# A change to a kernel

A Trainium2 kernel in raw Bass. Each change is traced through the code before it is run; then its result is given, and at the end why.

## The inputs

From the reference program:

~~~python
kernel_name = 'mk_gnn_preln_d1_gnn_r8_98e71b'
_drawn_inputs = setup_inputs
def setup_inputs(seed: int=0):
    np.random.seed(seed)
    _w = jnp.asarray
    def _rec_inputs():
        import jax
        import jax.numpy as jnp
        _gk = jax.random.key(seed)
        x = -0.0005121 + 1.001 * jax.random.normal(jax.random.fold_in(_gk, 1), (12500, 64), jnp.float32)
        _s = jax.random.randint(jax.random.fold_in(_gk, 2), (100000,), 0, 12500, jnp.int32)
        _d = jax.random.randint(jax.random.fold_in(_gk, 3), (100000,), 0, 12500, jnp.int32)
        _loop = jnp.arange(12500, dtype=jnp.int32)
        src = jnp.concatenate([_s, _d, _loop])
        dst = jnp.concatenate([_d, _s, _loop])
        _o = jnp.argsort(dst, stable=True)
        src = src[_o]
        dst = dst[_o]
        edge_weight1 = jax.random.uniform(jax.random.fold_in(_gk, 12), (212500, 1), jnp.float32, 0.0, 0.999999)
        return (x, src, dst, edge_weight1)
    x, src, dst, edge_weight1 = _rec_inputs()
    def _L0_gnn_setup():
        import jax, jax.numpy as jnp
        import numpy as np
        N_NODES = 6250
        N_EDGES = 100000
        NODE_NF = 64
        HIDDEN_NF = 128
        def _linear_params(key, fan_in, fan_out):
            kw, kb = jax.random.split(key)
            bound = 1.0 / np.sqrt(fan_in)
            W = jax.random.uniform(kw, (fan_in, fan_out), minval=-bound, maxval=bound, dtype=jnp.float32)
            b = jax.random.uniform(kb, (fan_out,), minval=-bound, maxval=bound, dtype=jnp.float32)
            return (W, b)
        key = jax.random.key(seed)
        ks = jax.random.split(key, 8)
        h = jax.random.normal(ks[0], (N_NODES, NODE_NF), dtype=jnp.float32)
        row = jax.random.randint(ks[1], (N_EDGES,), 0, N_NODES)
        col = jax.random.randint(ks[2], (N_EDGES,), 0, N_NODES)
        dist = jax.random.uniform(ks[3], (N_EDGES, 1), dtype=jnp.float32)
        eW1, eb1 = _linear_params(ks[4], 2 * NODE_NF + 1, HIDDEN_NF)
        eW2, eb2 = _linear_params(ks[5], HIDDEN_NF, HIDDEN_NF)
        nW1, nb1 = _linear_params(ks[6], HIDDEN_NF + NODE_NF, HIDDEN_NF)
        nW2, nb2 = _linear_params(ks[7], HIDDEN_NF, NODE_NF)
        return {'h': h, 'row': row, 'col': col, 'dist': dist, 'eW1': eW1, 'eb1': eb1, 'eW2': eW2, 'eb2': eb2, 'nW1': nW1, 'nb1': nb1, 'nW2': nW2, 'nb2': nb2}
    _L0_gnn_all = _L0_gnn_setup()
    _L0_gnn_in = {k: v for k, v in _L0_gnn_all.items() if k in ('eW1', 'eb1', 'eW2', 'eb2', 'nW1', 'nb1', 'nW2', 'nb2')}
    del _L0_gnn_all
    return {'x': x, 'src': src, 'dst': dst, 'edge_weight1': edge_weight1, 'L0_gnn_eW1': _L0_gnn_in['eW1'], 'L0_gnn_eb1': _L0_gnn_in['eb1'], 'L0_gnn_eW2': _L0_gnn_in['eW2'], 'L0_gnn_eb2': _L0_gnn_in['eb2'], 'L0_gnn_nW1': _L0_gnn_in['nW1'], 'L0_gnn_nb1': _L0_gnn_in['nb1'], 'L0_gnn_nW2': _L0_gnn_in['nW2'], 'L0_gnn_nb2': _L0_gnn_in['nb2']}
def setup_inputs(seed=0):
    import zlib
    import numpy as np
    out = dict(_drawn_inputs(seed))
    spreads = {}
    factors = {'edge_weight1': 43.543, 'L0_gnn_eb1': 2.706, 'L0_gnn_nb1': 4.602}
    for name, (base, spread) in spreads.items():
        noise = np.random.default_rng([zlib.crc32(name.encode()), seed]).standard_normal(out[name].shape)
        drawn = base * np.exp(spread * noise) if base else spread * noise
        out[name] = jnp.asarray(drawn.astype(out[name].dtype))
    for name, factor in factors.items():
        out[name] = (out[name] * factor).astype(out[name].dtype)
    return out
~~~

## The kernel

This version passes the check below. Parts that the changes do not touch are left out, as marked.

~~~python
import concourse.bass as bass
from concourse import mybir
from contextlib import ExitStack
N, NF, HF = 12500, 64, 128
E = 212500
P = 128
NB = (N + P - 1) // P
NPAD = NB * P
LAST = N - (NB - 1) * P
NBIN = NB + 1
C = 1664
LASTC = E - (P - 1) * C
GC = 4
SC = 32
NS = C // SC
LR = 2
R = 1 << LR
CHB = (SC * P + NBIN * (R - 1)) // (R * P) + 1
CH = CHB * P
CW = CHB * R
U = 4
NG = 469
# ... lines 23 to 28 stand in the diff
HC = SC // 2
def ge(eng, sem, val):
    if not isinstance(val, int) or val > 0:
        eng.wait_ge(sem, val)
def gnn(nc, x, src, dst, ew, eW1, eb1, eW2, eb2, nW1, nb1, nW2, nb2, out):
    fp32, bf16, i32, fp16 = mybir.dt.float32, mybir.dt.bfloat16, mybir.dt.int32, mybir.dt.float16
    ALU, ACT, AX = mybir.AluOpType, mybir.ActivationFunctionType, mybir.AxisListType
    ds = bass.ds
# ... lines 37 to 43 stand in the diff
        def sem(name):
            return ctx.enter_context(nc.semaphore(name))
        iof = sb("iof", [P, P], fp32)
        iob = sb("iob", [P, P], bf16)
        pidx = sb("pidx", [P, 1], fp32)
        identf = sb("identf", [P, P], fp32)
        identb = sb("identb", [P, P], bf16)
# ... lines 51 to 53 left out
        LD = sb("LD", [P, ND, P], bf16)
# ... lines 55 to 57 left out
        W1ab = sb("W1ab", [NF, 2, HF], fp32)
        c_bc = sb("c_bc", [P, HF], fp32)
        b2_bc = sb("b2_bc", [P, HF], fp32)
        msk = sb("msk", [P, 3], fp32)
        B2 = sb("B2", [P, U, HF], bf16)
        W2 = sb("W2", [HF, HF], fp32)
        eb1c = sb("eb1c", [HF, 1], fp32)
        nb1c = sb("nb1c", [HF, 1], fp32)
        nW1a = sb("nW1a", [NF, HF], fp32)
        nW1b = sb("nW1b", [HF, HF], fp32)
        nW2s = sb("nW2s", [HF, NF], fp32)
# ... lines 69 to 76 stand in the diff
            return BIG[:, a:a + n]
        VAL = part(0, 2 * C).rearrange("p (c w) -> p c w", w=2)
        SRC = part(2 * C, C).bitcast(i32)
        DST = part(3 * C, C).bitcast(i32)
        AO = [part(2 * C + k * GC * P, GC * P).rearrange("p (c a) -> p c a", a=P) for k in range(4)]
        o1 = 2 * C + 4 * GC * P
        BV = [part(o1 + k * 16 * CW, 16 * CW).rearrange("p (c v b) -> p c v b", v=2, b=CW) for k in range(2)]
        assert o1 + 32 * CW <= 4 * C
        o1 = 4 * C
        OHB = [part(o1 + k * 8 * CW, 8 * CW).rearrange("p (c b) -> p c b", b=CW) for k in range(2)]
        o1 += 16 * CW
        T32 = part(o1, C).bitcast(i32)
        AB = [part(o1 + k * GC * P, GC * P).rearrange("p (c a) -> p c a", a=P) for k in range(2)]
        o1 += 2 * GC * P
        OREC = o1
        REC = [part(o1 + k * CW * 4, CW * 4).bitcast(i32) for k in range(4)]
        o1 += 16 * CW
        HOT = SC * NBIN
        OHA = part(NPAD - HOT, HOT).bitcast(bf16)
        assert max(o1, 4 * C + 16 * CW + C) <= NPAD - HOT
        OHS = sb("OHS", [P, 2 * HOT], bf16)
        OH = [t.rearrange("p (u b r) -> p u b r", r=4, b=NBIN) for t in (OHA, OHS[:, :])]
        TWv = P3all[:, 0:2 * C].bitcast(fp32)
        BKN, LO = (P3all[:, a * C:(a + 1) * C] for a in (2, 3))
        NH = C // HC
        NQC = 4
        QC = C // NQC
        NF1 = NH // 8
        o1 = 4 * C
        HD = (NBIN + 15) // 16
        PLN = [P3all[:, o1 + j * (HD + 16) * QC:o1 + (j + 1) * (HD + 16) * QC] for j in range(2)]
        OA = [t[:, 0:HD * QC].rearrange("p (c h k) -> p c h k", h=HD, k=4) for t in PLN]
        OB = [t[:, HD * QC:].rearrange("p (l c) -> p l c", c=QC) for t in PLN]
# ... lines 110 to 116 left out
        CNT = scratch(HD, NH * 8).bitcast(fp16).rearrange("p (s l) -> p s l", l=16)
        SPREAD = scratch(HD, 8 * P).bitcast(fp16).rearrange("p (l b) -> p l b", b=P)
        PICK = scratch(4 * HD, 2 * HD).bitcast(fp16)[:, 0:4 * HD]
# ... lines 120 to 125 left out
        GA = sb("GA", [P, 4 * U * HF], fp32)
# ... lines 127 to 139 left out
        dd = ga([P, NS], fp32)
# ... lines 141 to 157 left out
        CB = 7
        NCH = NB // CB
# ... lines 160 to 164 left out
        b2s = XM[:, 0:3, :].rearrange("p a f -> p (a f)").bitcast(bf16).rearrange("p (q f) -> p q f", f=HF)
        b2r = SQ[:, 0:2, :].rearrange("p a f -> p (a f)")
        HT = [sb(f"HT{j}", [NF, CB * P], fp32) for j in range(2)]
        QS = [sb(f"QS{j}", [P, CB, HF], fp32) for j in range(2)]
        RS = [sb(f"RS{j}", [P, HF], fp32) for j in range(2)]
        RB = [sb(f"RB{k}", [P, U, 4], i32) for k in range(4)]
        G = [GA[:, k * HF:(k + 1) * HF] for k in range(4 * U)]
        OHb = [OHS[:, k * 512:(k + 1) * 512].rearrange("p (u a) -> p u a", a=P) for k in range(4)]
        OHT = [OHS[:, 2048 + k * 512:2048 + (k + 1) * 512] for k in range(2)]
# ... lines 174 to 177 left out
        F1 = E1 + E2
        IOJ = ED[:, 0:CH]
        IR = (NT + 15) // 16
        INI = ED[:, 3072:3072 + IR * 4].bitcast(i32)
        DCI = ED[:, CH:CH + NS * CHB].rearrange("p (s m) -> p s m", m=CHB)
        IOT = ED[:, 3584:3584 + NG]
        o1 = CH + NS * CHB
        MM = ED[:, o1:o1 + CH // 2].bitcast(bf16)
        MT = ED[:, o1 + CH // 2:o1 + CH // 2 + 256].bitcast(bf16)
# ... lines 187 to 193 stand in the diff
        s_x = [sem(f"s_x{j}") for j in range(2)]
# ... lines 195 to 203 stand in the diff
            return nc.values_load_multi_w_load_instructions(
                BT[0:1, ds(g * U, U)], engines=[engine], min_val=0, max_val=(NB - 1) * P,
                skip_runtime_bounds_check_because="BT is clipped to them when it is made")[1]
        block = ctx.enter_context(nc.Block())
        NU = 2 * SC // GC
        NR = NS // 2 * NU
# ... lines 210 to 215 left out
        when = {x: n for n, x in enumerate(x for x in map(step, range(NSLOT)) if x)}
# ... lines 217 to 219 left out
        def node_steps(parts):
            at = {}
            for q in range(NCH):
                t0 = 14 + 30 * q
                for name, off, f in parts:
                    if off is None:
                        for b in range(CB):
                            at.setdefault(t0 + 10 + 3 * b + name, []).append((f, q, b))
# ... lines 228 to 250 stand in the diff
            for t, a, sm in ((SRC, src, s["es"]), (DST, dst, s["ed"])):
                for r0, r1 in ((0, 112), (112, P - 1)):
                    e.dma_start(t[r0:r1, :], a[r0 * C:r1 * C].rearrange("(p c) -> p c", c=C)).then_inc(sm, 16)
                e.dma_start(t[P - 1:P, 0:LASTC], a[full:E].rearrange("(p c) -> p c", c=LASTC)).then_inc(sm, 16)
            e.wait_ge(s["ini"], 2)
            init_d = rec_d[0:16 * IR * P // R, :].rearrange("c (r w) -> (c r) w", w=4)
            for k in range(16):
                e.dma_start(init_d.rearrange("(a p r) w -> a p (r w)", a=16, p=P)[k], INI).then_inc(s["zero"], 16)
            for t, a in ((W1ab[:, 0, :], eW1[0:NF, :]), (W1ab[:, 1, :], eW1[NF:2 * NF, :]),
                         (c_bc[:, :], eW1[2 * NF:2 * NF + 1, :].broadcast_to([P, HF])),
                         (b2_bc[:, :], eb2.rearrange("(a n) -> a n", a=1).broadcast_to([P, HF])),
                         (W2[:, :], eW2), (eb1c[:, :], eb1.rearrange("(n a) -> n a", a=1)),
                         (nb1c[:, :], nb1.rearrange("(n a) -> n a", a=1)),
                         (nW1a[:, :], nW1[0:NF, :]), (nW1b[:, :], nW1[NF:NF + HF, :]), (nW2s[:, :], nW2),
                         (nb2_bc[:, :], nb2.rearrange("(a n) -> a n", a=1).broadcast_to([P, NF]))):
                e.dma_start(t, a).then_inc(s["w"], 16)
            def load_x(t, c0, nb, sm):
                rows = x[c0 * P:min(N, (c0 + nb) * P), :]
                k = rows.shape[0] // P
                e.dma_start(t[:, 0:k, :], rows[0:k * P, :].rearrange("(b p) f -> p b f", p=P)).then_inc(sm, 16)
                if k < nb:
                    e.dma_start(t[0:LAST, k, :], rows[k * P:, :]).then_inc(sm, 16)
            for q in range(NCH):
                ge(e, s["xm"], q - 1)
                if q == NCH - 1:
                    e.wait_ge(s["ms"], 4)
                load_x(XC[q % 2], q * CB, CB, s_x[q % 2])
                if q:
                    stage_out(e, q - 1)
            stage_out(e, NCH - 1)
# ... lines 281 to 283 left out
            def load_rec(i, k):
                g = i * 4 + k
                ge(e, s["st"], g - 3)
                ge(e, s["oh"], g - 3)
                e.dma_start(RB[k][:, :, :], rg[:, ds(g, 1), :, :].rearrange("p a u w -> p (a u) w"))\
                 .then_inc(s_rec[k], 16)
            for k in range(4):
                load_rec(0, k)
            with e.Fori(1, NG // 4) as i:
                for k in range(4):
                    load_rec(i, k)
# ... lines 295 to 309 stand in the diff
            e.memset(DST[:, LASTC:C], 0).then_inc(s["ms"], 1)
            e.memset(TWv[:, LASTC:C], 0.0).then_inc(s["ms"], 1)
            e.iota(iof[:, :], pattern=[[1, P]], base=0, channel_multiplier=0,
                   allow_small_or_imprecise_dtypes=True).then_inc(s["io"], 1)
            e.iota(pidx[:, :], pattern=[[0, 1]], base=0, channel_multiplier=1,
                   allow_small_or_imprecise_dtypes=True).then_inc(s["io"], 1)
            e.memset(ones[:, :], 1.0).then_inc(s["io"], 1)
            e.memset(onesf[:, :], 1.0).then_inc(s["io"], 1)
            e.memset(onef[:, :], 1.0).then_inc(s["io"], 1)
            iv = INI.rearrange("p (r w) -> p r w", w=4)
            e.memset(INI, 0).then_inc(s["cst"], 1)
            e.wait_ge(s["cst"], 1)
            e.memset(iv.bitcast(fp32)[:, :, 0:1], -1.0).then_inc(s["ini"], 1)
            e.iota(iv[:, :, 1:2], pattern=[[1, IR], [0, 1]], base=0, channel_multiplier=97).then_inc(s["ini"], 1)
            for t, pat, b0, cm in ((SI[:, :], [[CH, NS]], TRASH, 0), (DCI, [[CH // 2, NS], [P, CHB]], TRASH // 2, 1),
                                   (IOT, [[1, NG]], 0, 0), (IOJ, [[1, CH]], 0, 0), (IO4[:, :, :], [[1, NBIN], [0, 4]], 0, 0)):
                e.iota(t, pattern=pat, base=b0, channel_multiplier=cm,
                       allow_small_or_imprecise_dtypes=True).then_inc(s["io"], 1)
            e.wait_ge(s["zero"], 16 * 16)
            def rowhot(v):
                e.wait_ge(s["ps"], v // NU + 1)
                ge(e, s["so"], v - 3)
                o = v % NU * GC
                e.tensor_scalar(AO[v % 4][:, 0, :], iof[:, :], AF[v // NU % 2][:, o:o + 1], None, ALU.is_equal)\
                 .then_inc(s["a0"], 1)
            def scatter(q, c):
                if c == 0:
                    e.wait_ge(s["rec"], q + 1)
                else:
                    e.wait_ge(s["a1"], min(NR, 8 * q + 10 + c))
                e.indirect_dma_start(rec_d, bass.IndirectOffsetOnAxis(ap=IDX[q % 4][:, c:c + 1], axis=0),
                                     REC[q % 4][:, c * R * 4:(c + 1) * R * 4], None).then_inc(s[f"scat{q % 4}"], 16)
            for v in range(8 * (NS + 1) + 11):
                if v < NR and v % 2 == 0:
                    rowhot(v)
                for q, c in ((v // 8 - 1, v % 8 - 3), (v // 8 - 2, v % 8 + 5)):
# ... lines 346 to 352 stand in the diff
                    if u == 0:
                        ge(e, s["z1"], g - 3)
                        e.wait_ge(s_rec[k], i * 16 + 16)
                        e.sem_inc(s["gt"], 1)
                    e.indirect_dma_start(G[k * U + u], None, q_d,
                                         bass.IndirectOffsetOnAxis(ap=RB[k][:, u, 1:2], axis=0))\
# ... lines 359 to 361 left out
            with e.Fori(1, NG // 4) as i:
                for k in range(4):
                    gather(i, k)
            for k in range(NG % 4):
                gather(NG // 4, k)
        @block.vector
        def _(e):
            own = [0]
            def link(ins):
                own[0] += 1
                ins.then_inc(s_v, 1)
                e.wait_ge(s_v, own[0])
            def mark(ins):
                own[0] += 1
                ins.then_inc(s_v, 1)
                return own[0]
            e.wait_ge(s["io"], 5)
# ... lines 379 to 381 left out
            e.tensor_tensor(PICK, identf[0:4 * HD, 0:4 * HD], PICK, ALU.subtract).then_inc(s["pk"], 1)
# ... lines 383 to 387 left out
            for k in range(ND):
                ins = e.scalar_tensor_tensor(out=LD[:, k, :], in0=identf[:, :], scalar=float(1 << (POSB + k)),
                                             in1=Ls[:, :], op0=ALU.mult, op1=ALU.add)
            ins.then_inc(s["cm"], 1)
            e.wait_ge(s["es"], 48)
            for q in range(NQC):
                cs = slice(q * QC, (q + 1) * QC)
# ... lines 395 to 402 left out
                for b in range(16):
                    ins = e.tensor_scalar(OB[q % 2][:, b, :], LO[:, cs], float(b), None, ALU.is_equal)
                ins.then_inc(s["o1"], 1)
# ... lines 406 to 410 left out
            e.sem_inc(s["sp"], 1)
# ... lines 412 to 422 left out
            e.wait_ge(s["io"], 10)
            def onehot(b):
# ... lines 425 to 427 left out
                e.tensor_tensor(OH[i % 2][:, u:u + 2, :, :], iota_b, bk, ALU.is_equal).then_inc(s["o2"], 1)
            for b in range(LEAD):
                onehot(b)
            e.wait_ge(s["hc"], 1)
# ... lines 432 to 436 left out
            e.sem_inc(s["cc"], 1)
            e.wait_ge(s["lb"], 1)
# ... lines 439 to 443 left out
            e.sem_inc(s["dq"], 1)
            FIN = (NS - 1).bit_length() % 2
            def values():
                e.wait_ge(s["ed"], 48)
# ... lines 448 to 450 left out
            def block_tiles():
# ... lines 452 to 463 left out
                e.sem_inc(s["tl"], 1)
            def addresses():
                link(e.tensor_tensor(dl[:, :], gA[FIN][:, :], lbT[:, :], ALU.subtract))
                e.wait_ge(s["tb"], 1)
# ... lines 468 to 471 left out
                e.wait_ge(s["io"], 9)
                link(e.scalar_tensor_tensor(out=dl[:, :], in0=SI[:, :], scalar=cl[:, 2:3], in1=dl[:, :],
                                            op0=ALU.mult, op1=ALU.add))
                e.sem_inc(s["df"], 1)
            def differences():
                e.wait_ge(s["df"], 2)
# ... lines 478 to 482 left out
            def ranks(i, u):
                e.wait_ge(s["p2"], when[i, u] + 1)
                e.tensor_reduce(POS[i % 2].rearrange("p (r u) -> p r u", u=NU)[:, :, u],
                                banks[i % 2][:, 0:4 * NBIN].rearrange("p (b r) -> p r b", r=4),
                                axis=AX.X, op=ALU.max).then_inc(s["tt"], 1)
            def places(i):
                k = i % 2
                e.wait_ge(s["tt"], when[i, NU - 1] + 1)
# ... lines 491 to 497 left out
                e.tensor_tensor(BF[k][:, :], i2[:, :], i3[:, :], ALU.add).then_inc(s["ps"], 1)
# ... lines 499 to 512 left out
            def records(q):
# ... lines 514 to 516 left out
                rec = REC[k].rearrange("p (b w) -> p b w", w=4)
# ... lines 518 to 520 left out
                e.wait_ge(s["dd"], q + 1)
                m0 = mark(e.tensor_reduce(dsum[:, :], banks[4][:, 0:3 * CHB].rearrange("p (m k) -> p m k", k=3),
                                          axis=AX.X, op=ALU.add))
                e.tensor_copy(rec[:, :, 2:3].bitcast(fp32), z[:, CW:2 * CW].rearrange("p (b w) -> p b w", w=1))\
                 .then_inc(s["up"], 1)
# ... lines 526 to 530 left out
                e.scalar_tensor_tensor(out=IDX[k][:, :], in0=dsum[:, :], scalar=0.5, in1=DCI[:, q, :],
                                       op0=ALU.mult, op1=ALU.add).then_inc(s["dr"], 1)
                e.wait_ge(s_v, m2)
                e.tensor_scalar(rec[:, :, 0:1].bitcast(fp32), shi[:, :].rearrange("p (b w) -> p b w", w=1), -1.0,
                                None, ALU.add).then_inc(s["rec"], 1)
            def tile_blocks(k, half):
                if half == 0:
                    if k:
                        link(e.tensor_scalar(cl[:, 6:7], cl[:, 6:7], -float(NG), None, ALU.add))
                    e.tensor_scalar(MT[0:NB, 0:NG], IOT[0:NB, :],
                                    cl[0:NB, 6:7], None, ALU.is_ge).then_inc(s["m"], 1)
                else:
                    e.wait_ge(s["mb"], k + 1)
                    link(e.tensor_scalar(BT[0:1, k * NG:(k + 1) * NG], banks[0][0:1, 0:NG],
                                         float(NB - 1), float(HF), ALU.min, ALU.mult))
                    e.sem_inc(s["bt"], 1)
            def bc(t):
                return t.rearrange("p (b f) -> p b f", f=1).broadcast_to([P, CB, NF])
            def norm1(q, _):
# ... lines 550 to 556 left out
                if q == NCH - 3:
                    e.memset(X[:, CB - 1, :], 0.0).then_inc(s["ms"], 1)
                link(e.tensor_tensor(SQ[:, :, :], XM[:, :, :], XM[:, :, :], ALU.mult))
                link(e.tensor_reduce(st[:, 2, :], SQ[:, :, :], axis=AX.X, op=ALU.add))
                e.tensor_scalar(st[:, 2, :], st[:, 2, :], 1.0 / NF, EPS, ALU.mult, ALU.add).then_inc(s["var"], 1)
# ... lines 562 to 573 left out
            def rest2(q, b):
# ... lines 575 to 577 left out
                e.tensor_tensor(P3[2][:, o:o + HF], RS[B % 2][:, :],
                                P3[1][:, o:o + HF], ALU.subtract).then_inc(s["p3"], 1)
# ... lines 580 to 623 left out
            e.memset(AGG[:, OREC:NPAD], 0.0).then_inc(s["ad"], 1)
            def build(g, k, n):
# ... lines 626 to 628 left out
                for u in range(U):
                    ins = e.tensor_scalar(OHb[k][:, u, :], iob[:, :], RB[k][:, u, 0:1].bitcast(fp32),
                                          None, ALU.is_equal)
                ins.then_inc(s["oh"], 1)
            def weigh(i, k):
                for u in range(U):
                    e.wait_ge(s_g[k * U + u], i * 16 + 16)
                    ins = e.scalar_tensor_tensor(out=G[k * U + u], in0=c_bc[:, :],
                                                 scalar=RB[k][:, u, 2:3].bitcast(fp32),
                                                 in1=G[k * U + u], op0=ALU.mult, op1=ALU.add)
                ins.then_inc(s["st"], 1)
            def add(g, k):
                e.wait_ge(s["ap"], g + 1)
                vs = blocks(g, mybir.EngineType.DVE)
                for u, v in enumerate(vs):
                    e.wait_ge(s["ad"], g * U + (u + 1))
                    e.tensor_tensor(AGG[:, ds(v, P)], banks[6 + k % 2][:, u * P:(u + 1) * P],
                                    AGG[:, ds(v, P)], ALU.add).then_inc(s["ad"], 1)
            build(0, 0, 0)
            for k in range(4):
                build(k + 1, (k + 1) % 4, (k + 1) // 4)
                weigh(0, k)
                if k >= 2:
                    add(k - 2, k - 2)
            with e.Fori(1, NG // 4 - 1) as i:
                for k in range(4):
                    build(i * 4 + (k + 1), (k + 1) % 4, i + (k + 1) // 4)
                    weigh(i, k)
                    add(i * 4 + (k - 2), k % 4)
            for g in range(4 * (NG // 4 - 1), NG):
                if g + 1 < NG:
                    build(g + 1, (g + 1) % 4, (g + 1) // 4)
                weigh(g // 4, g % 4)
# ... lines 662 to 687 stand in the diff
            def warm():
                e.matmul(banks[7][:, :], ones[:, :],
                         ones[:, :].rearrange("p (a b) -> p a b", a=1).broadcast_to([P, 4, P]), start=True, stop=True)
            for k in range(20):
                warm()
            ring = (0, 1, 3, 5, 6, 7)
            def tally(h):
                q, f = h // (NH // NQC), h // 8
                if h % (NH // NQC) == 0:
                    e.wait_ge(s["o1"], q + 1)
                if h % 8 == 0:
                    ge(e, s["sm"], f - 5)
                for m in range(4):
                    c = HC * h - q * QC + m * 4
                    last = e.matmul(banks[ring[f % 6]][0:4 * HD, h % 8 * 64:h % 8 * 64 + 64],
# ... lines 703 to 705 left out
                if h % 8 == 7:
                    last.then_inc(s["f1"], 1)
                elif h % (NH // NQC) == NH // NQC - 1:
                    last.then_inc(s["oq"], 1)
            def pick(f):
                e.wait_ge(s["sm"], f + 1)
                ge(e, s["cs"], f - 1)
                v = SUMS[f % 2].rearrange("p (a j) -> p a j", j=4)
                for j in range(4):
                    last = e.matmul(banks[4 - f % 2 * 2][0:HD, 0:P], PICK.rearrange("p (h j) -> p j h", j=4)[:, j, :], v[:, :, j],
                                    start=(j == 0), stop=(j == 3))
                last.then_inc(s["rr"], 1)
            e.wait_ge(s["pk"], 1)
# ... lines 719 to 723 left out
            e.wait_ge(s["cs"], NF1)
            e.wait_ge(s["sp"], 1)
            for l in range(16):
                last = e.matmul(banks[2][:, 0:NH], SPREAD[:, l, :], CNT[:, :, l], start=(l == 0), stop=(l == 15))
            last.then_inc(s["hc"], 1)
            e.wait_ge(s["cc"], 1)
            e.matmul(banks[3][:, 0:NS], Lf[:, :], ccT[:, :], start=True, stop=True).then_inc(s["lb"], 1)
            e.wait_ge(s["cm"], 1)
            def ladder(i, u):
                z = banks[i % 2][:, 0:4 * NBIN]
                oh = OH[i % 2].rearrange("p u b r -> p u (b r)")
                e.wait_ge(s["o2"], 8 * i + u // 2 + 1)
                if u or i >= 2:
                    e.wait_ge(s["tt"], when[(i, u - 1) if u else (i - 2, NU - 1)] + 1)
                if u == 0:
                    e.wait_ge(s["lbb"], 4 * i + 4)
                    e.matmul(z, onesf[:, :], DG[:, :],
                             start=True, stop=False, skip_group_check=True).then_inc(s["bi"], 1)
# ... lines 742 to 745 left out
                e.matmul(z, LD[:, min(u, ND - 1), :], oh[:, u, :], start=False, stop=(u == NU - 1), skip_group_check=True)\
                 .then_inc(s["p2"], 1)
            def place(v):
# ... lines 749 to 751 left out
                e.wait_ge(s["bv"], v // 2 + 1)
                e.wait_ge(s["a0"], v // 2 + 1)
                e.wait_ge(s["a1"], v + 1)
                for k in range(GC):
                    last = e.matmul(banks[2 + q % 2][:, 0:2 * CW], AO[v % 4][:, k, :],
                                    BV[v // 2 % 2][:, v % 2 * GC + k, :, :].rearrange("p v b -> p (v b)"),
                                    start=(v % 8 == 0 and k == 0), stop=(v % 8 == 7 and k == GC - 1))
                last.then_inc(s["so"], 1)
            def chunks(q):
                e.wait_ge(s["mm"], 2 * q + 2)
                ge(e, s["dr"], q)
                for m in range(CHB):
                    last = e.matmul(banks[4][:, 3 * m:3 * m + 3], MM[0:NBIN, m * P:(m + 1) * P], dd3[0:NBIN, q, :],
                                    start=True, stop=True)
                last.then_inc(s["dd"], 1)
            def flip(q, hb):
# ... lines 768 to 774 left out
                for b in range(4 * hb, min(CB, 4 * hb + 4)):
                    last = e.matmul(banks[5][0:NF, (b - 4 * hb) * P:(b - 4 * hb + 1) * P],
                                    H[q % 2][:, b, :], identf[:, :], start=True, stop=True)
                last.then_inc(s["t1"] if hb else s["hd"], 1)
# ... lines 779 to 786 left out
            for t in range(NR + OFF + 3):
# ... lines 788 to 790 left out
                if t == 1:
                    e.wait_ge(s["tl"], 1)
                    e.matmul(banks[4][:, 0:1], Lf[:, :], cl[:, 4:5], start=True, stop=True).then_inc(s["tb"], 1)
                if t < OFF and step(t):
                    warm()
                if t == 3:
                    e.wait_ge(s["df"], 1)
                    e.matmul(banks[3][:, 0:NS], DM[:, :], dl[:, :], start=True, stop=True).then_inc(s["df"], 1)
# ... lines 799 to 802 left out
                if NSLOT < t <= NSLOT + 12 and (t - NSLOT - 1) % 3 == 0:
                    k = (t - NSLOT - 1) // 3
                    e.wait_ge(s["m"], k + 1)
                    e.matmul(banks[0][0:1, 0:NG], ones[0:NB, 0:1],
                             MT[0:NB, 0:NG],
                             start=True, stop=True).then_inc(s["mb"], 1)
                for f, q, b in node.get(t, ()):
                    f(q, b)
            def mA(g, k):
                e.wait_ge(s["oh"], g + 1)
                ge(e, s["oT"], g - 1)
                tp = TPb[k % 2]
                for u in range(U):
                    last = e.transpose(tp[:, u * P:(u + 1) * P], OHb[k][:, u, :], identb[:, :])
                last.then_inc(s["tp"], 1)
            def mB(g, k):
                vs = blocks(g, mybir.EngineType.PE)
                e.wait_ge(s["oT"], g + 1)
                e.wait_ge(s["st"], g + 1)
                ge(e, s["e1"], g - 1)
                for u, v in enumerate(vs):
                    z = banks[2 + k % 2][:, u * P:(u + 1) * P]
                    e.matmul(z, G[k * U + u], identf[:, :], is_transpose=True, start=True, stop=False)
                    for q in range(3):
                        last = e.matmul(z, P3[q][:, ds(v, HF)], OHT[k % 2][:, u * P:(u + 1) * P],
                                        start=False, stop=(q == 2))
                last.then_inc(s["z1"], 1)
            def mC(g, k):
                e.wait_ge(s["e1"], g + 1)
                ge(e, s["e2"], g - 1)
                z = banks[4 + k % 2]
                e.matmul(z[:, :], ones[:, :], B2[:, :, :].rearrange("p a b -> p (a b)"), start=True, stop=False)
                for u in range(U):
                    last = e.matmul(z[:, u * HF:(u + 1) * HF], E1[k % 2][:, u * P:(u + 1) * P], W2[:, :],
                                    start=False, stop=(u == U - 1))
                last.then_inc(s["z2"], 1)
            def mD(g, k):
                e.wait_ge(s["e2"], g + 1)
                e.wait_ge(s["of"], g + 1)
                ge(e, s["ad"], (g - 1) * U + 1)
                for u in range(U):
                    last = e.matmul(banks[6 + k % 2][:, u * P:(u + 1) * P], E2[k % 2][:, u * HF:(u + 1) * HF],
                                    OHf[k][:, u, :], start=True, stop=True)
                last.then_inc(s["ap"], 1)
# ... lines 847 to 852 stand in the diff
                    mD(k - 2, k - 2)
# ... lines 854 to 866 stand in the diff
                mC(g - 1, (g - 1) % 4)
                mB(g, g % 4)
            mD(NG - 2, (NG - 2) % 4)
# ... lines 870 to 901 stand in the diff
            e.wait_ge(s["es"], 48)
            ewf = ew.rearrange("n a -> (n a)")
            for r0, r1 in ((0, 112), (112, P - 1)):
                e.dma_start(TWv[r0:r1, :], ewf[r0 * C:r1 * C].rearrange("(p c) -> p c", c=C)).then_inc(s["edc"], 16)
            e.dma_start(TWv[P - 1:P, 0:LASTC], ewf[full:E].rearrange("(p c) -> p c", c=LASTC)).then_inc(s["edc"], 16)
            def sums(f):
                e.wait_ge(s["f1"], f + 1)
                ge(e, s["rr"], f - 1)
                e.activation(SUMS[f % 2], banks[(0, 1, 3, 5, 6, 7)[f % 6]][0:4 * HD, :], ACT.Copy).then_inc(s["sm"], 1)
            def cnt(f):
                e.wait_ge(s["rr"], f + 1)
                e.activation(CNT[:, 8 * f:8 * f + 8, :].rearrange("p s l -> p (s l)"), banks[4 - f % 2 * 2][0:HD, 0:P],
                             ACT.Copy).then_inc(s["cs"], 1)
            def base(i):
                e.wait_ge(s["dq"], 1)
                ge(e, s["bi"], i)
                for r in range(4):
                    e.activation(DG[:, :].rearrange("p (b r) -> p b r", r=4)[:, :, r], identf[:, 0:NBIN], ACT.Copy,
                                 scale=lbR[:, 4 * i + r:4 * i + r + 1]).then_inc(s["lbb"], 1)
            def away(v):
                e.wait_ge(s["ps"], v // NU + 1)
                ge(e, s["a1"], v - 1)
                o = v % NU * GC
                for k in range(v % 2 == 0, GC):
                    ins = e.activation(AB[v % 2][:, k, :], iof[:, :], ACT.Abs,
                                       bias=AFn[v // NU % 2][:, o + k:o + k + 1])
                ins.then_inc(s["ab"], 1)
            def rowhot(v):
                e.wait_ge(s["ab"], v + 1)
                ge(e, s["so"], v - 3)
                k = int(v % 2 == 0)
                e.activation(AO[v % 4][:, k:GC, :], AB[v % 2][:, k:GC, :], ACT.Relu, scale=-1.0, bias=onesf[:, 0:1])\
                 .then_inc(s["a1"], 1)
            def chunksign(q, h):
# ... lines 936 to 938 left out
                e.activation(MM[0:NBIN, c], IOJ[0:NBIN, c], ACT.Sign, bias=lbn[0:NBIN, q:q + 1]).then_inc(s["mm"], 1)
# ... lines 940 to 942 left out
            def tohT(q, hb):
                if hb == 0 and q >= 2:
                    e.wait_ge(s_hq[q % 2], 32 * (q // 2))
# ... lines 946 to 949 left out
                e.activation(HT[q % 2][:, hb * 512:hb * 512 + n], banks[5][0:NF, 0:n], ACT.Copy).then_inc(s["ht"], 1)
            def split1(q, b):
# ... lines 952 to 956 left out
                e.activation(QS[q % 2][:, b, :], z[:, HF:2 * HF], ACT.Copy).then_inc(s["qc"], 1)
            def split2(q, b):
# ... lines 959 to 961 left out
                e.activation(P3[1][:, o:o + HF], RS[B % 2][:, :], ACT.Copy).then_inc(s["p2c"], 1)
# ... lines 963 to 970 left out
            e.wait_ge(s["edc"], 48)
            e.activation(VAL[:, :, 1:2], TWv.rearrange("p (c w) -> p c w", w=1), ACT.Copy).then_inc(s["vw"], 1)
# ... lines 973 to 984 left out
            def tcopy(g, k):
                e.wait_ge(s["tp"], g + 1)
                ge(e, s["z1"], g - 1)
                e.activation(OHT[k % 2], TPb[k % 2], ACT.Copy).then_inc(s["oT"], 1)
                ge(e, s["ap"], g - 3)
                e.activation(OHf[k], OHb[k], ACT.Copy).then_inc(s["of"], 1)
            def silu1(g, k):
                e.wait_ge(s["z1"], g + 1)
                ge(e, s["z2"], g - 1)
                e.activation(E1[k % 2], banks[2 + k % 2][:, :], ACT.Silu, bias=eb1c[:, :]).then_inc(s["e1"], 1)
            def silu2(g, k):
# ... lines 996 to 1022 stand in the diff
def kernel(**inputs):
    import numpy as _np
    import concourse.bacc as _bacc
    from concourse import mybir as _mybir
    from concourse.bass_utils import run_bass_kernel_spmd as _run
    nc = _bacc.Bacc("TRN2", target_bir_lowering=False, num_devices=1)
    arrays, args = {}, []
    for name in _INS:
        a = _np.ascontiguousarray(inputs[name])
        arrays[f"in_{name}"] = a
        args.append(nc.dram_tensor(f"in_{name}", a.shape, _mybir.dt.from_np(a.dtype), kind="ExternalInput").ap())
    out = nc.dram_tensor("out_0", (N, NF), _mybir.dt.float32, kind="ExternalOutput").ap()
    gnn(nc, *args, out)
    return _run(nc, [arrays], core_ids=[0]).results[0]["out_0"]
~~~

## The check

Each version is built for the chip and then run in the instruction-level simulator with its race detector on. The run must end, and the outputs must be finite and agree with the reference within bounds. A version can fail by a data race, a semaphore race, a deadlock, NaN or inf, wrong values, a read of memory that it has not written, or a refusal by the build. The simulator fills memory that was never written with NaN and refuses most reads of bytes that still belong to an earlier tile.

## Change 1, to the kernel above

~~~diff
--- before.py
+++ after.py
@@ -23,6 +23,9 @@
 NT = NG * U
 TRASH = NT * P // R
 CPT = P // R
+NFC = N // 512
+LASTF = (N - NFC * 512) // 4
+assert NFC * 512 + 4 * LASTF == N
 EPS = 1e-5
 POSB = 13
 ND = 24 - POSB
@@ -37,7 +40,8 @@
     rec_d = nc.dram_tensor("rec_d", (TRASH + NS * CH, R * 4), i32).ap()
     rows_d = rec_d[0:TRASH, :].rearrange("c (r w) -> (c r) w", w=4)
     q_d = nc.dram_tensor("q_d", (NPAD, HF), fp32).ap()
-    hT_d = nc.dram_tensor("hT_d", (NF, NPAD), fp32).ap()
+    hT_d = nc.dram_tensor("hT_d", (NF, NPAD + P), fp32).ap()
+    u_d = nc.dram_tensor("u_d", (HF, NPAD), fp32).ap()
     with ExitStack() as ctx:
         def sb(name, shape, dt):
             return ctx.enter_context(nc.sbuf_tensor(name, shape, dt))
@@ -69,8 +73,8 @@
         nb2_bc = sb("nb2_bc", [P, NF], fp32)
         P3all = sb("P3", [P, 3 * NPAD], bf16)
         P3 = [P3all[:, q * NPAD:(q + 1) * NPAD] for q in range(3)]
-        XA = P3all[:, 0:2 * NB * NF].bitcast(fp32).rearrange("p (b f) -> p b f", f=NF)
-        HA = P3all[0:NF, 2 * NB * NF:2 * NB * NF + 2 * NPAD].bitcast(fp32)
+        XA = P3all[:, 0:2 * NFC * 4 * NF].bitcast(fp32).rearrange("p (c f) -> p c f", f=4 * NF)
+        UA = P3all[:, 2 * NFC * 4 * NF:2 * NFC * 4 * NF + 2 * NPAD].bitcast(fp32)
         BIG = sb("BIG", [P, NPAD], fp32)
         AGG = BIG
         def part(a, n):
@@ -187,7 +191,10 @@
         assert o1 + CH // 2 + 256 <= 3072
         banks = [ctx.enter_context(nc.psum_tensor(f"bk{i}", [P, 512], fp32)) for i in range(8)]
         TPb = [banks[k][:, :].bitcast(bf16)[:, 0:512] for k in range(2)]
-        names = ("es sp bt pk oq sm cs rr hc fb cst io w ms ed edc o1 f1 cc lb tl tb df dq m mb o2 p2 tt lbb bi cm vw ps bv a0 ab a1 so mm dd dr up rec "
+        HU = HT[0][:, 0:P]
+        US = QS[0][:, 0, :]
+        XL = GA[:, 0:4 * NF]
+        names = ("hl um uc us fa es sp bt pk oq sm cs rr hc fb cst io w ms ed edc o1 f1 cc lb tl tb df dq m mb o2 p2 tt lbb bi cm vw ps bv a0 ab a1 so mm dd dr up rec "
                  "xm sq h t1 ht pq p1 r1 p2c p3 qc fin htd qd ini scat0 scat1 scat2 scat3 "
                  "gt oh st ad tp z1 z2 ap oT of e1 e2 zero var rt hd fz fu fo fd outs one").split()
         s = {n: sem("s_" + n) for n in names}
@@ -195,9 +202,11 @@
         s_hq = [sem(f"s_hq{j}") for j in range(2)]
         s_rec = [sem(f"s_rec{k}") for k in range(4)]
         s_g = [sem(f"s_g{k}") for k in range(4 * U)]
-        QB = 12
-        NQ = (NB + QB - 1) // QB
+        QC3 = 3
+        NQ = NFC // QC3 + 1
+        assert NFC % QC3 == 0
         s_fx = [sem(f"s_fx{k}") for k in range(NQ)]
+        s_fy = [sem(f"s_fy{k}") for k in range(NQ)]
         s_v = sem("s_v")
         NW = 12
         def blocks(g, engine):
@@ -228,23 +237,23 @@
                     else:
                         at.setdefault(t0 + off, []).append((f, q, None))
             return at
-        nchunk = [min(4, NB - 4 * q) for q in range((NB + 3) // 4)]
         full = (P - 1) * C
         def stage_out(e, q):
             e.wait_ge(s["ht"], 2 * (q + 1))
             e.dma_start(hT_d[:, q * CB * P:(q + 1) * CB * P], HT[q % 2][:, :]).then_inc(s_hq[q % 2], 16)
+            if q == NCH - 1:
+                e.dma_start(hT_d[:, NPAD:NPAD + P], HT[q % 2][:, 0:P]).then_inc(s_hq[q % 2], 16)
             e.wait_ge(s["qc"], CB * (q + 1))
             e.dma_start(q_d[q * CB * P:(q + 1) * CB * P, :].rearrange("(b p) f -> p b f", p=P),
                         QS[q % 2][:, :, :]).then_inc(s_hq[q % 2], 16)
         def store(e, q):
-            a, b = q * QB, min(NB, (q + 1) * QB)
-            e.wait_ge(s["fo"], min(len(nchunk), (b + 3) // 4))
-            rows = out[a * P:min(N, b * P), :]
-            k = rows.shape[0] // P
-            e.dma_start(rows[0:k * P, :].rearrange("(b p) f -> p b f", p=P), XA[:, a:a + k, :])\
-             .then_inc(s["outs"], 16)
-            if k < b - a:
-                e.dma_start(rows[k * P:, :], XA[0:LAST, a + k, :]).then_inc(s["outs"], 16)
+            e.wait_ge(s["fo"], min(NFC + 1, QC3 * (q + 1)))
+            if q < NQ - 1:
+                e.dma_start(out[q * QC3 * 512:(q + 1) * QC3 * 512, :].rearrange("(c p j) f -> p c (j f)", p=P, j=4),
+                            XA[:, q * QC3:(q + 1) * QC3, :]).then_inc(s["outs"], 16)
+            else:
+                e.dma_start(out[NFC * 512:N, :].rearrange("(p j) f -> p (j f)", j=4), XL[0:LASTF, :])\
+                 .then_inc(s["outs"], 16)
         @block.sync
         def _(e):
             e.wait_ge(s["ms"], 3)
@@ -295,15 +304,26 @@
             for k in range(NG % 4):
                 load_rec(NG // 4, k)
             e.wait_ge(s["z1"], NG)
-            for j in range(2):
-                e.wait_ge(s_hq[j], 32 * (NCH // 2))
+            e.wait_ge(s["us"], 16 * NB)
+            def load_u(q):
+                a, b = q * QC3 * 512, min(NPAD, (q + 1) * QC3 * 512)
+                e.dma_start(UA[:, a:b], u_d[:, a:b]).then_inc(s_fx[q], 16)
+            def load_nodes(q):
+                if q < NQ - 1:
+                    e.dma_start(XA[:, q * QC3:(q + 1) * QC3, :],
+                                x[q * QC3 * 512:(q + 1) * QC3 * 512, :].rearrange("(c p j) f -> p c (j f)", p=P, j=4))\
+                     .then_inc(s_fy[q], 16)
+                else:
+                    e.dma_start(XL[0:LASTF, :], x[NFC * 512:N, :].rearrange("(p j) f -> p (j f)", j=4))\
+                     .then_inc(s_fy[q], 16)
+            load_u(0)
             for q in range(NQ):
-                a, b = q * QB, min(NB, (q + 1) * QB)
-                e.dma_start(HA[:, a * P:b * P], hT_d[:, a * P:b * P]).then_inc(s_fx[q], 16)
-                load_x(XA[:, a:b, :], a, b - a, s_fx[q])
+                if q + 1 < NQ:
+                    load_u(q + 1)
+                load_nodes(q)
             for q in range(NQ):
                 store(e, q)
-            e.wait_ge(s["outs"], 16 * (NQ + 1))
+            e.wait_ge(s["outs"], 16 * NQ)
         @block.gpsimd
         def _(e):
             e.memset(SRC[:, LASTC:C], NB * P).then_inc(s["ms"], 1)
@@ -346,7 +366,7 @@
                     if 0 <= q < NS and 0 <= c < CHB:
                         scatter(q, c)
             e.wait_ge(s_hq[0], 32 * (NCH // 2))
-            e.wait_ge(s_hq[1], 32 * (NCH // 2))
+            e.wait_ge(s_hq[1], 32 * (NCH // 2) + 16)
             def gather(i, k):
                 g = i * 4 + k
                 for u in range(U):
@@ -662,26 +682,34 @@
                 add(g - 2, (g - 2) % 4)
             for g in (NG - 2, NG - 1):
                 add(g, g % 4)
+            def chunk(c):
+                return (XA[:, c, :], P) if c < NFC else (XL[0:LASTF, :], LASTF)
             def bias(q):
-                a, b = q * QB, min(NB, (q + 1) * QB)
-                e.wait_ge(s_fx[q], 32 + 16 * (b == NB))
-                for lo, hi, rows in ((a, min(b, NB - 1), P), (NB - 1, b, LAST)):
-                    if lo < hi:
-                        nbb = nb2_bc[0:rows, :].rearrange("p (a f) -> p a f", a=1).broadcast_to([rows, hi - lo, NF])
-                        e.tensor_tensor(XA[0:rows, lo:hi, :], XA[0:rows, lo:hi, :], nbb, ALU.add).then_inc(s["fb"], 1)
-            for q in range(NQ):
-                bias(q)
-            for q, nb in enumerate(nchunk):
-                e.wait_ge(s["fu"], q + 1)
-                a = 4 * q
-                e.wait_ge(s["fb"], min(NQ, (a + nb - 1) // QB + 1) + (a + nb == NB))
-                z = banks[4 + q % 3][:, 0:nb * NF].rearrange("p (b f) -> p b f", f=NF)
-                full_b = nb - (a + nb == NB)
-                if full_b:
-                    ins = e.tensor_tensor(XA[:, a:a + full_b, :], z[:, 0:full_b, :], XA[:, a:a + full_b, :], ALU.add)
-                if full_b < nb:
-                    ins = e.tensor_tensor(XA[0:LAST, NB - 1, :], z[0:LAST, full_b, :], XA[0:LAST, NB - 1, :], ALU.add)
-                ins.then_inc(s["fo"], 1)
+                e.wait_ge(s_fy[q], 16)
+                if q < NQ - 1:
+                    t, rows, k = XA[:, q * QC3:(q + 1) * QC3, :].rearrange("p c (j f) -> p (c j) f", f=NF), P, 4 * QC3
+                else:
+                    t, rows, k = XL[0:LASTF, :].rearrange("p (j f) -> p j f", f=NF), LASTF, 4
+                e.tensor_tensor(t, t, nb2_bc[0:rows, :].rearrange("p (a f) -> p a f", a=1).broadcast_to([rows, k, NF]),
+                                ALU.add).then_inc(s["fb"], 1)
+            def hidden(c):
+                w = 512 if c < NFC else 4 * LASTF
+                e.wait_ge(s["fz"], c + 1)
+                e.wait_ge(s_fx[c // QC3], 16)
+                u = UA[:, c * 512:c * 512 + w]
+                e.tensor_tensor(u, banks[c % 4][:, 0:w], u, ALU.add).then_inc(s["fa"], 1)
+            def finish(c):
+                t, rows = chunk(c)
+                e.wait_ge(s["fu"], c + 1)
+                e.wait_ge(s["fb"], c // QC3 + 1)
+                e.tensor_tensor(t, banks[4 + c % 3][0:rows, 0:4 * NF], t, ALU.add).then_inc(s["fo"], 1)
+            for c in range(NFC + 3):
+                if c <= NFC:
+                    hidden(c)
+                if c >= 2:
+                    if (c - 2) % QC3 == 0:
+                        bias((c - 2) // QC3)
+                    finish(c - 2)
         @block.tensor
         def _(e):
             e.wait_ge(s["io"], 5)
@@ -847,6 +875,10 @@
             e.wait_ge(s["p3"], NB)
             e.wait_ge(s["qc"], NB)
             e.wait_ge(s["bt"], 4)
+            def node_part(i):
+                e.wait_ge(s["hl"], i * 16 + 16)
+                ge(e, s["uc"], i)
+                e.matmul(banks[0][:, 256:256 + P], nW1a[:, :], HU, start=True, stop=True).then_inc(s["um"], 1)
             for k in range(4):
                 mA(k, k)
                 if k >= 2:
@@ -854,13 +886,17 @@
                 if k >= 1:
                     mC(k - 1, k - 1)
                 mB(k, k)
-            with e.Fori(1, NG // 4) as i:
-                for k in range(4):
-                    g = i * 4 + k
-                    mA(g, k)
-                    mD(i * 4 + (k - 2), (k - 2) % 4)
-                    mC(i * 4 + (k - 1), (k - 1) % 4)
-                    mB(g, k)
+            node_part(0)
+            for lo, hi in ((1, NB), (NB, NG // 4)):
+                with e.Fori(lo, hi) as i:
+                    for k in range(4):
+                        g = i * 4 + k
+                        mA(g, k)
+                        mD(i * 4 + (k - 2), (k - 2) % 4)
+                        mC(i * 4 + (k - 1), (k - 1) % 4)
+                        mB(g, k)
+                    if hi == NB:
+                        node_part(i)
             for g in range(4 * (NG // 4), NG):
                 mA(g, g % 4)
                 mD(g - 2, (g - 2) % 4)
@@ -870,32 +906,25 @@
             mC(NG - 1, (NG - 1) % 4)
             mD(NG - 1, (NG - 1) % 4)
             e.wait_ge(s["ad"], NT + 1)
-            def inner(q):
-                nb = nchunk[q]
-                a = 4 * q
-                for r0 in range(a // QB, (a + nb - 1) // QB + 1):
-                    e.wait_ge(s_fx[r0], 32 + 16 * (r0 == NQ - 1))
-                ge(e, s["fd"], q - 3)
-                z = banks[q % 4][:, 0:nb * P]
-                warm()
-                e.matmul(z, nW1b[:, :], AGG[:, q * 512:q * 512 + nb * P], start=True, stop=False)
-                warm()
-                e.matmul(z, nW1a[:, :], HA[:, q * 512:q * 512 + nb * P], start=False, stop=True).then_inc(s["fz"], 1)
-            def outer(r):
-                e.wait_ge(s["fd"], r + 1)
-                ge(e, s["fo"], r - 2)
-                warm()
-                warm()
-                for b in range(nchunk[r]):
-                    last = e.matmul(banks[4 + r % 3][:, b * NF:(b + 1) * NF], F1[r % 4][:, b * P:(b + 1) * P],
+            def inner(c):
+                w = 512 if c < NFC else 4 * LASTF
+                ge(e, s["fa"], c - 3)
+                e.matmul(banks[c % 4][:, 0:w], nW1b[:, :], AGG[:, c * 512:c * 512 + w], start=True, stop=True)\
+                 .then_inc(s["fz"], 1)
+            def outer(c):
+                w, rows = (512, P) if c < NFC else (4 * LASTF, LASTF)
+                e.wait_ge(s["fd"], c + 1)
+                ge(e, s["fo"], c - 2)
+                hid = F1[c % 4][:, 0:w].rearrange("p (n j) -> p j n", j=4)
+                for j in range(4):
+                    last = e.matmul(banks[4 + c % 3][0:rows, j * NF:(j + 1) * NF], hid[:, j, :],
                                     nW2s[:, :], start=True, stop=True)
                 last.then_inc(s["fu"], 1)
-            nq = len(nchunk)
-            for q in range(0, nq + 2, 2):
-                for r in range(q, min(q + 2, nq)):
-                    inner(r)
-                for r in range(max(q - 2, 0), min(q, nq)):
-                    outer(r)
+            for c in range(NFC + 3):
+                if c <= NFC:
+                    inner(c)
+                if c >= 2:
+                    outer(c - 2)
         @block.scalar
         def _(e):
             e.wait_ge(s["ms"], 3)
@@ -996,27 +1025,45 @@
                 e.wait_ge(s["z2"], g + 1)
                 ge(e, s["ap"], g - 1)
                 e.activation(E2[k % 2], banks[4 + k % 2][:, :], ACT.Silu).then_inc(s["e2"], 1)
+            def load_h(i):
+                e.dma_start(HU, hT_d[:, ds(i * P, P)]).then_inc(s["hl"], 16)
+            def node_part(i):
+                e.wait_ge(s["um"], i + 1)
+                ge(e, s["us"], i * 16)
+                e.activation(US, banks[0][:, 256:256 + P], ACT.Copy).then_inc(s["uc"], 1)
+                e.wait_ge(s["uc"], i + 1)
+                e.dma_start(u_d[:, ds(i * P, P)], US).then_inc(s["us"], 16)
+                load_h(i + 1)
             e.wait_ge(s["w"], 16 * 11)
+            e.wait_ge(s_hq[0], 32 * (NCH // 2))
+            e.wait_ge(s_hq[1], 32 * (NCH // 2) + 16)
+            load_h(0)
             for k in range(4):
                 tcopy(k, k)
                 if k:
                     silu2(k - 1, k - 1)
                 silu1(k, k)
-            with e.Fori(1, NG // 4) as i:
-                for k in range(4):
-                    g = i * 4 + k
-                    tcopy(g, k)
-                    silu2(i * 4 + (k - 1), (k - 1) % 4)
-                    silu1(g, k)
+            for lo, hi in ((1, NB), (NB, NG // 4)):
+                with e.Fori(lo, hi) as i:
+                    for k in range(4):
+                        g = i * 4 + k
+                        tcopy(g, k)
+                        silu2(i * 4 + (k - 1), (k - 1) % 4)
+                        if k == 0 and hi == NB:
+                            node_part(i - 1)
+                        silu1(g, k)
+                if hi == NB:
+                    node_part(NB - 1)
             for g in range(4 * (NG // 4), NG):
                 tcopy(g, g % 4)
                 silu2(g - 1, (g - 1) % 4)
                 silu1(g, g % 4)
             silu2(NG - 1, (NG - 1) % 4)
-            for q, nb in enumerate(nchunk):
-                e.wait_ge(s["fz"], q + 1)
-                ge(e, s["fu"], q - 3)
-                e.activation(F1[q % 4][:, 0:nb * P], banks[q % 4][:, 0:nb * P], ACT.Silu, bias=nb1c[:, :])\
+            for c in range(NFC + 1):
+                w = 512 if c < NFC else 4 * LASTF
+                e.wait_ge(s["fa"], c + 1)
+                ge(e, s["fu"], c - 3)
+                e.activation(F1[c % 4][:, 0:w], UA[:, c * 512:c * 512 + w], ACT.Silu, bias=nb1c[:, :])\
                  .then_inc(s["fd"], 1)
 _INS = ["x", "src", "dst", "edge_weight1", "L0_gnn_eW1", "L0_gnn_eb1", "L0_gnn_eW2", "L0_gnn_eb2",
         "L0_gnn_nW1", "L0_gnn_nb1", "L0_gnn_nW2", "L0_gnn_nb2"]
~~~

### Trace

1. Hunks in order.
- Constants: `NFC = 24`, `LASTF = 53`; 24·512 + 4·53 = 12500.
- `hT_d` gains P columns; `u_d` [128, 12544] is new.
- `XA` becomes [P, 24, 256] fp32; `UA` replaces `HA`; both lie in `P3all`.
- `HU` = `HT[0]`, `US` = `QS[0]`, `XL` = `GA[:, 0:256]`; new semaphores `hl um uc us fa`, and `s_fy`.
- `QC3 = 3`, `NQ = 9`.
- `stage_out` has a third DMA at the last q; `store` is reshaped.
- Sync: waits on `us`, then `load_u` and `load_nodes`. GpSimd: `s_hq[1]` target +16.
- Vector: `bias`, `hidden`, `finish`.
- Tensor: `node_part` in bank 0 columns 256:384, loop split at NB=98, new `inner` and `outer`.
- Scalar: `load_h`, `node_part`, split loop, tail Silu reading `UA`.

2. Space. `XA` takes 12288 bf16 columns, `UA` the next 25088, ending at 37376, below 3·12544 = 37632. `UA` and the u_d rows use all 128 partitions, HF=128. The semaphores come to about 133, under the 256 on the core, of which some are reserved.

3. `s_hq` totals. NCH = 14. `s_hq[0]` receives 7·32 = 224. `s_hq[1]` receives 224 + 16 = 240, the extra belonging to q=13. GpSimd and Scalar wait for 224 and 240, both full counts. `tohT` waits `32 * (q // 2)` only for q up to 13, whose target of 192 precedes the extra increment. HT[0] and QS[0] are drained by then, so `HU` and `US` are free.

4. Does `nW1a` arrive before the Tensor queue reads it? Scalar waits `s["w"]` for 176, then `load_h(0)`; Tensor waits `hl` ≥ 16, which follows that wait. Closed.

5. Trip counts. Tensor `node_part`: 0, then i = 1..97, 98 in all. Scalar: `node_part(i - 1)` for i = 1..97 gives 0..96, then `node_part(NB - 1)`. `load_h(98)` reads columns 12544:12672, which the added stage_out DMA wrote. `hl` has one DMA in flight: the next load is issued only after `um` ≥ i+1. `us` likewise, by `ge(e, s["us"], i * 16)`; the copy into `US` is finished before its store because of `e.wait_ge(s["uc"], i + 1)`. The final `us` is 98·16, what Sync waits for.

6. Does a deadlock arise in the loop? Tensor `node_part(i)` needs `load_h(i)`, issued by Scalar in trip i at k=0 after `um` ≥ i, from Tensor's trip i-1. Tensor's mB(4i+1) and later need Scalar's progress past that point. Nothing circular.

7. Bank 0 within the loop. `TPb[0]` is fp32 columns 0:256 of bank 0; the node result is 256:384 of the same bank. The bytes are disjoint, but the Trainium skill's PSUM page states that a TensorE write and a ScalarE read in one bank and quadrant at once collide even on disjoint columns, so order is needed per bank.
- Tensor `node_part(i)` write against tcopy(4i+2): mB(4i+3) has waited `oT` ≥ 4i+4. Ordered.
- Scalar's read for i-1 sits after tcopy(4i), which waited `tp` ≥ 4i+1, so mA(4i) has completed.
- The next Tensor write to bank 0 is mA(4i+2). Before it mC(4i) waits `e1` ≥ 4i+1, signalled by silu1(4i), which is after the Scalar read and its `uc` wait. Ordered.

8. Bank 0 at the seam. At the end of its i=97 trip, Tensor runs `node_part(97)`, then enters the second loop with mA(392, 0). That writes four transposes to `TPb[0]`, bank 0. Its waits are `oh` ≥ 393 and `oT` ≥ 391. The second is already met. `oh` for 392 is posted by Vector's build(392), at trip 97, k=3; the head of `build` is left out, but for the slot's reuse it would need readers of group 388, not the new copy.
Scalar here runs silu1(391), then `node_part(97)` outside the loop, before tcopy(392). It waits `um` ≥ 98 and `us` ≥ 1552, then `e.activation(US, banks[0][:, 256:256 + P], ACT.Copy)`. No `tp` ≥ 393 wait stands before it, unlike the in-loop placement.

9. Could another wait order that pair? Tensor waits for `uc` only in `node_part`, and 97 is its last, asking `uc` ≥ 97, the copy of 96. mD, mC(391) and mB(392) come after mA(392). mB(392) does wait for tcopy(392), but that is too late for mA(392). So mA(392)'s writes of bank 0 and the copy's read of bank 0 have no order in either direction on the printed lines. They can also be near in time: both follow mB(391), with the Silu on one side and one fp32 matmul on the other.

10. Values in the tail. `hid` takes columns 4n+j of a chunk, so output partition n at j·64 is node 512c+4n+j, matching `(c p j) f -> p c (j f)`. The last chunk has w = 212, 53 rows, contiguous in `out`. u = nW1aᵀh is added to the AGG product, bias `nb1c` in Silu: the same sum as before.

11. Tail ordering. inner(c) reuses bank c%4 after `fa` ≥ c-3, hidden(c-4). F1[c%4] is rewritten after `fu` ≥ c-3, outer(c-4). outer(c) waits `fo` ≥ c-2, finish(c-3). bias(q) precedes finish(3q), and bias(8) falls at chunk 24. `XL` overlays gather slots 0 and 1, whose last reader mB is covered by `z1` ≥ NG; P3's readers are covered too. Stores wait `fo` = 3(q+1) or 25; `outs` = 144 = 9·16. Vector's finish(c-2) needs outer(c-2), which needs hidden(c-2), Silu and finish(c-5), and both Vector steps come earlier on its queue: no cycle.

12. Weighing. Counts, layouts, aliases and tail hand-offs hold. The fault is at the seam between the two loops: Tensor's transposes of group 392 write bank 0 while nothing orders Scalar's last node copy out of bank 0. The overlapped bytes differ, so values would be right unless the hardware collides; the forecast depends on the detector treating the bank as the unit. A PSUM bank conflict is the expected first failure.

Verdict before the run: it fails with a data race (chance of passing: 32 in 100).

### Result

The version failed with a data race.

~~~text
PsumBankConflict: PSUM bank conflict (core 0): Activation READ(bk0) and the earlier PE WRITE(bk0) both use PSUM bank 0, partitions 0-31, and nothing orders them: the earlier instruction is PE instruction #15284 and engine Activation is only synchronized with PE instructions through #15280.
Prior Instruction I-15484 :  PE Matmult out=[dt.bfloat16@bk0_set+384:[[1024, 128], [1, 128]]] in=[dt.bfloat16@identb_set:[[128, 128], [1, 128]], dt.bfloat16@OHS_set+384:[[6336, 128], [1, 128]]] start_tensor_calc=True stop_tensor_calc=True is_transpose=True tile_size=(128, 128) tile_position=(0, 0)  update:S[s_tp]++1
Current Instruction I-20924 : ACT Activation wait:S[s_us]>=1552 out=[dt.float32@QS0_set:[[896, 128], [1, 128]]] in=[dt.float32@bk0_set+256:[[512, 128], [1, 128]], 0, 1, 0] func=ActivationFunctionType.Copy  update:S[s_uc]++1
~~~

## Trying a fix

Steps 8 and 9 found it: PE #15284, a transpose of group 392 into bank 0, is unordered with `node_part(97)`'s copy, identified by `s_us` >= 1552 = 97*16. Before `mA(392, 0)` the Tensor queue must wait for `uc` >= `NB`. Inside the loops every pair is already ordered.

~~~diff
--- before.py
+++ after.py
@@ -898,4 +898,6 @@
                     if hi == NB:
                         node_part(i)
+                if hi == NB:
+                    e.wait_ge(s["uc"], NB)
             for g in range(4 * (NG // 4), NG):
                 mA(g, g % 4)
~~~

The last `uc` increment comes from the copy of node block 97, so the wait puts that read before the transposes of group 392. No cycle arises: the copy needs `um` >= 98, posted before the wait, `z1` >= 392 through `silu1(391)`, and the store of block 96. `uc` ends at 98, exactly `NB`. The remaining risk is the new tail over `XA`, `UA` and `XL`, which the first failure kept from being run; its printed hand-offs hold. Chance of passing: 84 in 100.

The patched version failed with a semaphore race.

~~~text
SemaphoreRace: The program ends on core 0 but no engine of the core is ordered after these semaphore increments. Wait for each on core 0 before the program ends (a plain Pool drain also waits for Pool's own DMAs):
  semaphore $100 s_hl: Activation (I-20928) (incremented it to 1584)
~~~

### A second try, on top of the first

The first fault is gone: no bank conflict is reported, and a second fault that it hid now shows. The message says that no engine is ordered after the increment taking `s_hl` to 1584. `load_h` is issued once as `load_h(0)` and once by each of the 98 calls of Scalar's `node_part`, so 99 DMAs add 99*16 = 1584. Tensor's last wait, in `node_part(97)`, asks for 97*16+16 = 1568. Change 1 made `node_part` end in `load_h(i + 1)`, and its call with `NB - 1` issues `load_h(98)`, a read of the padding into `HU` that nobody awaits. Step 5 counted that load but not its completion. A repair is a wait for 16*(`NB` + 1) on some queue. The end of the Scalar queue keeps the uniform loop body and holds up no later work there.

~~~diff
--- before.py
+++ after.py
@@ -1068,4 +1068,5 @@
                 e.activation(F1[c % 4][:, 0:w], UA[:, c * 512:c * 512 + w], ACT.Silu, bias=nb1c[:, :])\
                  .then_inc(s["fd"], 1)
+            e.wait_ge(s["hl"], 16 * (NB + 1))
 _INS = ["x", "src", "dst", "edge_weight1", "L0_gnn_eW1", "L0_gnn_eb1", "L0_gnn_eW2", "L0_gnn_eb2",
         "L0_gnn_nW1", "L0_gnn_nb1", "L0_gnn_nW2", "L0_gnn_nb2"]
~~~

The new wait counts all 99 completions, 16*(98 + 1) = 1584, so it can be met and nothing stays outstanding on `s_hl`. The 99th load is issued after `um` >= 98, which follows Tensor's wait for 1568, so it does not disturb that wait. The message lists only this semaphore. What remains is a value error in the tail, whose row mapping and chunk widths agree when recounted. Chance of passing: 90 in 100.

The patched version passed the check.

The pass bears out both waits together; the patched version was not run on a chip. They cure the faults. The wait on `uc` gives up the overlap of the last node copy with `mA(392, 0)`. The wait on `hl` keeps `load_h(98)`, whose data nothing uses. Not issuing that load would be another mend: the waits up to 1568 would then cover every load, and the added columns of `hT_d` and their DMA could go.

## Why change 1 failed

The deciding rule is in both the first message and the Trainium skill's PSUM page: two engines on one bank and quadrant must be ordered, even on disjoint columns. The page reports `PSUM_COLLISION` and wrong read data on trn2 when such accesses overlap, so a run on a chip could end with that error or with wrong values. Before the change this loop used bank 0 only for `TPb[0]`, where `tp` and `oT` order the transposes and `tcopy`.

The second message gives the other rule: some engine of the core must be ordered after every DMA's semaphore increment before the program ends. Before the change there was neither `hl` nor `load_h`.

The trace in hindsight. The forecast was right. Steps 8 and 9 decided it: they hold, down to the missing `tp` ≥ 393 wait and Tensor's last `uc` wait of 97. Step 8 notes that the head of `build` is left out and reasons about it from slot reuse; the report that nothing orders the pair bears out that `build` does not wait for the new copy, but does not show which readers it waits for. The doubt in step 12, whether the detector treats the bank as the unit, is settled: it reported accesses to different bytes of bank 0. The trace named no second fault. Step 5 followed `load_h(98)` to the columns it reads but did not ask who waits for its completion, and the bank conflict hid that until the first patch.

To carry over. When software-pipelined work shares a PSUM bank with another stream and its last instance is peeled out of the loop, recheck that instance against the next loop's first write to the bank. It may have lost the ordering that its position in the loop body gave, and disjoint columns do not replace it. Where each instance also issues the next one's load, check that the load issued by the last instance is waited for or not issued.
